# A change to a kernel

A Trainium2 kernel in raw Bass. Each change is traced through the code before it is run; then its result is given, and at the end why.

## The inputs

From the reference program:

~~~python
kernel_name = 'mk_adj_resnorm_d1_adj_512_e4be7f'
_drawn_inputs = setup_inputs
def setup_inputs(seed: int = 0):
    np.random.seed(seed)
    _w = jnp.asarray
    def _rec_inputs():
        import jax
        import jax.numpy as jnp
        _gk = jax.random.key(seed)
        x = 7.22e-05 + 1 * jax.random.normal(jax.random.fold_in(_gk, 1), (16, 1024, 512), jnp.float32)
        _a = jax.random.bernoulli(jax.random.fold_in(_gk, 2), 0.015625, (1024, 1024))
        _a = jnp.logical_or(_a, jnp.swapaxes(_a, -1, -2))
        _a = jnp.logical_or(_a, jnp.eye(1024, dtype=bool))
        _af = _a.astype(jnp.float32)
        adj = _af
        return x, adj
    x, adj = _rec_inputs()
    def _L0_gnn_setup():
        import jax, jax.numpy as jnp
        import numpy as np
        B, N, D = (8, 2048, 512)
        key = jax.random.key(seed)
        k1, k2, k3, k4, k5 = jax.random.split(key, 5)
        neuron_states = jax.random.normal(k1, (B, N, D), dtype=jnp.float32)
        adjacency = jax.random.randint(k2, (N, N), 0, 2).astype(jnp.float32)
        scale = 1.0 / np.sqrt(D)
        Wq = jax.random.normal(k3, (D, D), dtype=jnp.float32) * scale
        Wk = jax.random.normal(k4, (D, D), dtype=jnp.float32) * scale
        Wv = jax.random.normal(k5, (D, D), dtype=jnp.float32) * scale
        return {'neuron_states': neuron_states, 'adjacency': adjacency, 'Wq': Wq, 'Wk': Wk, 'Wv': Wv}
    _L0_gnn_all = _L0_gnn_setup()
    _L0_gnn_in = {k: v for k, v in _L0_gnn_all.items() if k in ('Wq', 'Wk', 'Wv', )}
    del _L0_gnn_all
    return {
        "x": x,
        "adj": adj,
        "L0_gnn_Wq": _L0_gnn_in["Wq"],
        "L0_gnn_Wk": _L0_gnn_in["Wk"],
        "L0_gnn_Wv": _L0_gnn_in["Wv"],
    }
def setup_inputs(seed=0):
    import zlib
    import numpy as np
    out = dict(_drawn_inputs(seed))
    spreads = {}
    factors = {}
    for name, (base, spread) in spreads.items():
        noise = np.random.default_rng([zlib.crc32(name.encode()), seed]).standard_normal(out[name].shape)
        drawn = base * np.exp(spread * noise) if base else spread * noise
        out[name] = jnp.asarray(drawn.astype(out[name].dtype))
    for name, factor in factors.items():
        out[name] = (out[name] * factor).astype(out[name].dtype)
    return out
~~~

## The kernel

This version passes the check below. Parts that the changes do not touch are left out, as marked.

~~~python
from contextlib import ExitStack
import concourse.bass as bass
from concourse import mybir
F32 = mybir.dt.float32
F32R = mybir.dt.float32r
ALU = mybir.AluOpType
ACT = mybir.ActivationFunctionType
AX = mybir.AxisListType
P = 128
BANK = 512
DMA = 16
EPS = 1e-5
X11, X12, X22, S1, S2, S3, S4, X21 = range(8)
B11, B21, B22, T1, T2, T3, T4 = range(7)
LEFT = {1: X11, 2: X12, 3: S4, 4: X22, 5: S1, 6: S2, 7: S3}
RIGHT = {1: B11, 2: B21, 3: B22, 4: T4, 5: T1, 6: T2, 7: T3}
# ... lines 17 to 20 left out
def adjacency_attention_layernorm(nc, x, xT, adj, wq, wk, wvT, a_kept, w_kept, out):
    B, N, D = x.shape
    KD = D // P
    MT = N // P
# ... lines 25 to 30 left out
    COPIES = (P // Q) ** 2
    SQRING = 2
    CRING = 3
    RRING = 4
    with ExitStack() as ctx:
        def sb(name, shape, dt):
            return ctx.enter_context(nc.sbuf_tensor(name, shape, dt))
        def sem(name):
            return ctx.enter_context(nc.semaphore(name))
        x_hi = sb("x_hi", [P, 8, 2, BANK], F32R)
        x_lo = sb("x_lo", [P, 8, 2, BANK], F32R)
        yv = sb("yv", [P, 14 * 2 * BANK], F32R)
        aw = sb("aw", [P, 14 * BANK], F32R)
        rel = sb("rel", [P, MT, N], F32)
        scr = sb("scr", [P, 6, N], F32)
        squares = sb("squares", [P, SQRING, BANK], F32)
        square_sum = sb("square_sum", [P, HALVES, BANK], F32)
        res = sb("res", [P, RRING, D], F32)
        block_sums = sb("block_sums", [P, N // Q], F32)
        quad_sums = sb("quad_sums", [P, MT, P // Q], F32)
        norm2 = sb("norm2", [P, MT], F32)
        rnorm = sb("rnorm", [P, MT], F32)
        minus_half = sb("minus_half", [P, MT], F32)
        stats = sb("stats", [P, 6], F32)
# ... lines 55 to 64 stand in the diff
        a_stored = sem("a_stored")
        w_stored = sem("w_stored")
        a_loaded = sem("a_loaded")
        w_loaded = sem("w_loaded")
        const_set = sem("const_set")
        w_hi_made = sem("w_hi_made")
        w_split = sem("w_split")
# ... lines 72 to 78 stand in the diff
        x_hi_made = sem("x_hi_made")
        x_split = sem("x_split")
        x_sum = sem("x_sum")
        y_done = sem("y_done")
        y_p1 = sem("y_p1")
        y_w = sem("y_w")
        y_q = sem("y_q")
        y_c11 = sem("y_c11")
        y_c12 = sem("y_c12")
        y_c22 = sem("y_c22")
        y_t1 = sem("y_t1")
        y_t2 = sem("y_t2")
        y_t4 = sem("y_t4")
        y_hi_made = [sem(f"y_hi_made{q}") for q in range(7)]
        y_split = [sem(f"y_split{q}") for q in range(7)]
        s_done = sem("s_done")
        s_p1 = sem("s_p1")
        s_u2 = sem("s_u2")
        s_r = sem("s_r")
        s_c22 = sem("s_c22")
        s_c21 = sem("s_c21")
        s_c12 = sem("s_c12")
        s_m11 = sem("s_m11")
# ... lines 102 to 107 left out
        v_hi_made = sem("v_hi_made")
# ... lines 109 to 124 left out
        v_hi = yv[:, 0:8 * BANK].rearrange("p (m e) -> p m e", m=MT)
        v_lo = yv[:, 8 * BANK:16 * BANK].rearrange("p (m e) -> p m e", m=MT)
# ... lines 127 to 135 left out
        x_raw = scr[:, 0:4, :]
# ... lines 137 to 142 left out
        def c11(i):
            return rel[:, i, 0:BANK]
        def c12(i):
            return rel[:, i, BANK:N]
        def c21(i):
            return rel[:, HT + i, 0:BANK]
        def c22(i):
            return rel[:, HT + i, BANK:N]
        y_p1_raw, y_c11_raw, y_b22_raw = [c11(0), c11(1)], [c12(0), c12(1)], [c22(0), c22(1)]
        y_b21_raw, y_t2_raw = [c11(2), c11(3)], [c21(2), c21(3)]
        y_t1_raw, y_t4_raw = [c12(2), c12(3)], [c22(2), c22(3)]
        def adj_of(m, half):
            return scr[:, adj_slot[m], half * BANK:(half + 1) * BANK]
        y_bank = {"a": (bank[0], bank[1]), "b": (bank[2], bank[3]), "c": (bank[4], bank[5])}
        y_into = {1: "a", 2: "a", 3: "a", 4: "b", 5: "b", 6: "c", 7: "c"}
        s_bank = [{"a": (bank[6], bank[7]), "c": (bank[0], bank[1]), "b": (bank[2], bank[3])},
                  {"a": (bank[4], bank[5]), "c": (bank[6], bank[7]), "b": (bank[0], bank[1])}]
        s_into = {1: "a", 2: "a", 3: "b", 5: "b", 4: "c", 6: "c", 7: "c"}
        def v_bank(m):
            return bank[(2 + m) % 8]
# ... lines 163 to 167 left out
        for pair in range(2):
            for block_name in ("m11", "m22", "m21", "m12"):
                square_order += [(block_name, 2 * pair), (block_name, 2 * pair + 1)]
        block_of = {"m11": c11, "m12": c12, "m21": c21, "m22": c22}
        masked_sem = {"m11": s_m11, "m12": s_m12, "m21": s_m21, "m22": s_m22}
# ... lines 173 to 176 left out
        SQUARES = len(square_order)
        xT_v = xT.rearrange("b (k p) n -> b p k n", p=P)
        x_v = x.rearrange("b (t p) d -> b p t d", p=P)
# ... lines 180 to 197 stand in the diff
        @block.sync
        def _(sp):
# ... lines 200 to 224 stand in the diff
            def wait_stored(b, t):
                sp.wait_ge(out_stored[t % RRING], b * (2 * DMA) + (t // RRING + 1) * DMA)
            def batch(b, last):
                sp.wait_ge(x_split, b * 8 + 8)
# ... lines 229 to 234 stand in the diff
                sp.wait_ge(s_m12, b * HT + 2)
                load_adj(7)
                if not last:
                    sp.wait_ge(s_m21, b * HT + HT)
                    sp.wait_ge(s_m22, b * HT + HT)
                    load_x(b + 1)
                    sp.wait_ge(s_m12, b * HT + HT)
                    load_adj(2)
                    load_adj(3)
                    sp.wait_ge(v_done, b * MT + MT)
                    sp.dma_start(aw[:, :].bitcast(F32), a_kept).then_inc(a_loaded, DMA)
                for t in range(MT):
                    store(b, t)
                    if t > 0:
                        wait_stored(b, t - 1)
                        if t - 1 < RRING:
                            load_res(b, t - 1 + RRING)
                        elif not last:
                            load_res(b + 1, t - 1 - RRING)
                wait_stored(b, MT - 1)
                if not last:
                    load_res(b + 1, MT - 1 - RRING)
            with sp.Fori(0, B - 1) as b:
                batch(b, False)
            batch(B - 1, True)
        @block.tensor
        def _(pe):
            def product(bank_ap, pairs, first, ready=None):
                on = not first
                for i, ((l_hi, l_lo), (r_hi, r_lo)) in enumerate(pairs):
                    if ready:
                        pe.wait_ge(*ready[i])
                    pe.matmul(bank_ap, l_hi, r_hi, start=first and i == 0, stop=False, skip_group_check=on)
                    pe.matmul(bank_ap, l_hi, r_lo, start=False, stop=False, skip_group_check=on)
                    mm = pe.matmul(bank_ap, l_lo, r_hi, start=False, stop=i == len(pairs) - 1, skip_group_check=on)
                return mm
            for k in range(KD):
# ... lines 272 to 289 stand in the diff
                        if k == 5:
                            pe.wait_ge(o_taken, b * MT + (2 + j + 1))
                        if k == 6:
                            pe.wait_ge(o_taken, b * MT + (4 + j + 1))
                        if k == 2:
                            pe.wait_ge(y_p1, b * 2 + (j + 1))
                        if k == 4:
                            pe.wait_ge(y_w, b * 2 + (j + 1))
                        if k == 7:
                            pe.wait_ge(y_q, b * 2 + (j + 1))
# ... lines 300 to 306 stand in the diff
            def s_products(b, pair):
                for k in S_ROUNDS:
                    left, right = LEFT[k], RIGHT[k]
                    if pair == 0:
                        pe.wait_ge(y_split[right], b * 2 + 2)
                    for i in (2 * pair, 2 * pair + 1):
                        j = i % 2
                        if k == 1 and pair == 0:
                            pe.wait_ge(o_taken, b * MT + (6 + j + 1))
                        if k == 1 and pair == 1:
                            pe.wait_ge(y_c22, b * 2 + (j + 1))
                        if k == 6 and pair == 0:
                            pe.wait_ge(y_c12, b * 2 + (j + 1))
                        if k == 6 and pair == 1:
                            pe.wait_ge(s_m11, b * HT + (j + 1))
                        if k == 5 and pair == 0:
                            pe.wait_ge(y_split[T3], b * 2 + (j + 1))
                        if k == 5 and pair == 1:
                            pe.wait_ge(s_c21, b * HT + (j + 1))
                        if k == 2:
                            pe.wait_ge(s_p1, b * HT + (i + 1))
                        if k == 7:
                            pe.wait_ge(s_u2, b * HT + (i + 1))
                        if k == 4:
# ... lines 331 to 337 stand in the diff
            def v_products(b):
                pe.wait_ge(w_loaded, b * DMA + DMA)
                for m in range(MT):
                    if m < 2:
                        pe.wait_ge(s_c12, b * HT + (m + 1))
                    elif m < 4:
                        pe.wait_ge(s_m11, b * HT + (m + 1))
                    elif m < 6:
                        pe.wait_ge(s_c21, b * HT + (m - 1))
# ... lines 347 to 353 stand in the diff
            def outputs(b):
                for t in range(MT):
                    c = t % CRING
                    if t < 2:
                        pe.wait_ge(v_split, b * MT + (7 + t))
                    pe.wait_ge(chunk_split, b * MT + (t + 1))
# ... lines 360 to 366 stand in the diff
                y_products(b)
                s_products(b, 0)
                s_products(b, 1)
                v_products(b)
                outputs(b)
            with pe.Fori(0, B) as b:
                batch(b)
# ... lines 374 to 382 stand in the diff
                act.activation(x_hi[:, q, :, :], raw_of[q], ACT.Copy).then_inc(x_hi_made, 1)
            for k in range(KD):
                act.wait_ge(wqk_loaded[k], 2 * DMA)
                act.activation(wq_hi[:, k, :], wq_raw[:, k, :], ACT.Copy).then_inc(w_hi_made, 1)
# ... lines 387 to 440 stand in the diff
                    act.wait_ge(blocks_turned, b * HALVES + (half_of[name] + 1))
                    target = square_sum[:, half_of[name], :]
                else:
# ... lines 444 to 447 left out
            def chunk(b, t):
                if t < CRING:
                    act.wait_ge(s_done, b * S_COUNT + S_COUNT)
                    for masked in (s_m11, s_m22, s_m21, s_m12):
                        act.wait_ge(masked, b * HT + HT)
                else:
                    act.wait_ge(o_done, b * MT + (t - CRING + 1))
# ... lines 455 to 465 stand in the diff
                s_copy(b, 2)
                s_copy(b, 3)
                for name, i in square_order[6:]:
                    square(b, name, i)
                for m in range(MT):
                    v_piece(b, m)
                    if m in (1, 2):
                        chunk(b, m - 1)
                chunk(b, 2)
                if not last:
                    act.wait_ge(v_done, b * MT + MT)
                for t in range(MT):
                    if not last:
                        for q in {0: (X22, X21), 1: (X11, X12), 2: (S1,), 3: (S3,), 4: (S2,), 5: (S4,)}.get(t, ()):
# ... lines 480 to 488 stand in the diff
                dve.wait_ge(x_hi_made, b * 8 + x_place[q])
                dve.tensor_tensor(x_lo[:, q, :, :], raw_of[q], x_hi[:, q, :, :].bitcast(F32),
                                  ALU.subtract).then_inc(x_split, 1)
            for k in range(KD):
                dve.wait_ge(w_hi_made, 2 * k + 1)
                dve.tensor_tensor(wq_lo[:, k, :], wq_raw[:, k, :], wq_hi[:, k, :].bitcast(F32),
                                  ALU.subtract).then_inc(w_split, 1)
                dve.wait_ge(w_hi_made, 2 * k + 2)
                dve.tensor_tensor(wk_lo[:, k, :], wk_raw[:, k, :], wk_hi[:, k, :].bitcast(F32),
# ... lines 498 to 582 stand in the diff
                    dve.tensor_tensor(c21(i), c21(i), adj_of(HT + i, 0), ALU.mult).then_inc(s_m21, 1)
# ... lines 584 to 596 stand in the diff
                dve.tensor_tensor(chunk_lo[t % CRING], rel[:, :, cols(t)], chunk_hi[t % CRING].bitcast(F32),
                                  ALU.subtract).then_inc(chunk_split, 1)
            def norms(b):
# ... lines 600 to 603 left out
                dve.tensor_reduce(block_sums[:, :], squares[:, :, :].rearrange("p h (c q) -> p (h c) q", q=Q),
                                  AX.X, ALU.add).then_inc(blocks_summed, 1)
                dve.wait_ge(blocks_summed, b + 1)
                for to in range(P // Q):
                    for of in range(P // Q):
                        dve.tensor_copy(quad_sums[Q * to:Q * (to + 1), :, of],
                                        block_sums[Q * of:Q * (of + 1), to::P // Q]).then_inc(quads_placed, 1)
                dve.wait_ge(quads_placed, b * COPIES + COPIES)
                dve.tensor_reduce(norm2[:, :], quad_sums[:, :, :], AX.X, ALU.add).then_inc(norm2_made, 1)
            def output(b, t):
                slot = t % RRING
# ... lines 615 to 621 stand in the diff
                dve.drain()
                dve.bn_aggr(mean_var[:, :], stats[:, :]).then_inc(mean_var_made, 1)
                dve.wait_ge(mean_var_made, b * MT + (t + 1))
                dve.tensor_scalar(var_eps[:, :], mean_var[:, 1:2], EPS, None, ALU.add).then_inc(var_made, 1)
            def normalise(b, t):
                slot = t % RRING
# ... lines 628 to 636 stand in the diff
                    if m in (1, 2):
                        chunk(b, m - 1)
                    if m == 3:
                        norms(b)
                chunk(b, 2)
                for t in range(MT):
                    if not last:
                        for q in {0: (X22, X21), 1: (X11, X12), 2: (S1,), 3: (S3,), 4: (S2,), 5: (S4,)}.get(t, ()):
                            x_piece(b + 1, q)
                    output(b, t)
# ... lines 647 to 655 stand in the diff
            pool.sem_inc(o_taken, MT)
            pool.sem_inc(square_added, SQRING)
            pool.sem_inc(blocks_turned, HALVES)
            pool.sem_inc(a_loaded, DMA)
            pool.wait_ge(const_set, 1)
            def x_sum_of(b, q):
                if q == S1:
                    pool.wait_ge(x_split, b * 8 + x_place[X21])
                    pool.tensor_tensor(raw_of[S1], raw_of[X21], raw_of[X22], ALU.add).then_inc(x_sum, 1)
                if q == S3:
                    pool.wait_ge(x_sum, b * 4 + x_sum_place[S1])
                    pool.wait_ge(x_loaded[0], b * DMA + DMA)
                    pool.tensor_tensor(raw_of[S3], raw_of[X11], raw_of[X21], ALU.subtract).then_inc(x_sum, 1)
                if q == S2:
                    pool.wait_ge(x_split, b * 8 + x_place[X11])
                    pool.wait_ge(x_sum, b * 4 + x_sum_place[S3])
                    pool.tensor_tensor(raw_of[S2], raw_of[S1], raw_of[X11], ALU.subtract).then_inc(x_sum, 1)
                if q == S4:
                    pool.wait_ge(x_split, b * 8 + x_place[X12])
                    pool.wait_ge(x_sum, b * 4 + x_sum_place[S2])
# ... lines 676 to 682 stand in the diff
                pool.tensor_tensor(y_t1_raw[j], y_b22_raw[j], y_t2_raw[j], ALU.subtract).then_inc(y_t1, 1)
            def t4_raw(b, j):
                pool.wait_ge(y_c12, b * 2 + (j + 1))
                pool.tensor_tensor(y_t4_raw[j], y_b21_raw[j], y_t2_raw[j], ALU.subtract).then_inc(y_t4, 1)
            def y_lo_piece(b, q, j, source):
                pool.wait_ge(y_hi_made[q], b * 2 + (j + 1))
                pool.tensor_tensor(y_lo[:, q, j, :], source, y_hi[:, q, j, :].bitcast(F32),
                                   ALU.subtract).then_inc(y_split[q], 1)
            def y_blocks(b):
                t1_raw(b, 0)
                t1_raw(b, 1)
                y_lo_piece(b, T1, 0, y_t1_raw[0])
                t4_raw(b, 0)
                y_lo_piece(b, T1, 1, y_t1_raw[1])
                t4_raw(b, 1)
                y_lo_piece(b, T4, 0, y_t4_raw[0])
                y_lo_piece(b, T4, 1, y_t4_raw[1])
            def mask22(b, i):
                pool.wait_ge(adj_loaded[HT + i], b * DMA + DMA)
                pool.wait_ge(s_c22, b * HT + (i + 1))
                pool.tensor_tensor(c22(i), c22(i), adj_of(HT + i, 1), ALU.mult).then_inc(s_m22, 1)
# ... lines 704 to 710 left out
            def s_blocks(b):
                for name, i in square_order:
                    if name == "m22" and i % 2 == 0:
                        mask22(b, i)
                        mask22(b, i + 1)
                    if (name, i) not in firsts:
                        add_square(b, name, i)
# ... lines 718 to 723 left out
            def batch(b, last):
                y_blocks(b)
                s_blocks(b)
                power_norm(b)
                if not last:
                    x_sum_of(b + 1, S1)
                    x_sum_of(b + 1, S3)
                power_var(b, 0)
                if not last:
                    x_sum_of(b + 1, S2)
                power_var(b, 1)
                if not last:
                    x_sum_of(b + 1, S4)
                for t in range(2, MT):
                    power_var(b, t)
# ... lines 739 to 741 left out
def kernel(x, adj, L0_gnn_Wq, L0_gnn_Wk, L0_gnn_Wv):
# ... lines 743 to 758 left out
    w_kept = nc.dram_tensor("w_kept", (P, 8 * BANK), F32).ap()
# ... lines 760 to 763 left out
~~~

## The check

Each version is built for the chip and then run in the instruction-level simulator with its race detector on. The run must end, and the outputs must be finite and agree with the reference within bounds. A version can fail by a data race, a semaphore race, a deadlock, NaN or inf, wrong values, a read of memory that it has not written, or a refusal by the build. The simulator fills memory that was never written with NaN and refuses most reads of bytes that still belong to an earlier tile.

## Change 1, to the kernel above

~~~diff
--- before.py
+++ after.py
@@ -55,10 +55,11 @@
         mean_var = sb("mean_var", [P, 2], F32)
         var_eps = sb("var_eps", [P, 1], F32)
         rstd = sb("rstd", [P, 1], F32)
-        bank = [ctx.enter_context(nc.psum_tensor(f"bank{i}", [P, BANK], F32)) for i in range(8)]
+        banks = ctx.enter_context(nc.psum_tensor("banks", [P, 8, BANK], F32))
+        bank = [banks[:, i, :] for i in range(8)]
         wqk_loaded = [sem(f"wqk_loaded{k}") for k in range(KD)]
         wv_loaded = sem("wv_loaded")
-        x_loaded = [sem(f"x_loaded{d}") for d in range(2)]
+        x_loaded = [sem(f"x_loaded{n}") for n in range(2)]
         adj_loaded = [sem(f"adj_loaded{m}") for m in range(MT)]
         res_loaded = [sem(f"res_loaded{r}") for r in range(RRING)]
         out_stored = [sem(f"out_stored{r}") for r in range(RRING)]
@@ -72,7 +73,6 @@
         wv_hi_made = sem("wv_hi_made")
         wv_split = sem("wv_split")
         a_done = sem("a_done")
-        a_copied = sem("a_copied")
         a_sum = sem("a_sum")
         a_hi_made = sem("a_hi_made")
         a_split = sem("a_split")
@@ -180,18 +180,27 @@
         out_v = out.rearrange("b (t p) d -> b p t d", p=P)
         adj_v = adj.rearrange("(m p) n -> p m n", p=P)
         w_stage = rel[:, :, :].rearrange("p m (a n) -> p (m a) n", n=BANK)
-        wq_raw, wk_raw, wv_raw, a_raw = (w_stage[:, KD * i:KD * (i + 1), :] for i in range(4))
-        split_stage = yv[:, 0:24 * BANK].rearrange("p (i n) -> p i n", n=BANK)
-        wq_hi, wq_lo, wk_hi, wk_lo, wv_hi0, wv_lo0 = (split_stage[:, KD * i:KD * (i + 1), :] for i in range(6))
-        wv_split_stage = yv[:, 16 * BANK:24 * BANK]
+        wq_raw, wv_raw, wk_raw, a_sums = (w_stage[:, KD * i:KD * (i + 1), :] for i in range(4))
+        def staged(first):
+            return yv[:, first * BANK:(first + KD) * BANK].rearrange("p (i n) -> p i n", n=BANK)
+        wq_hi, wv_hi0, wq_lo, wk_hi, wv_lo0, wk_lo = (staged(first) for first in (0, 4, 8, 12, 18, 22))
+        w_kept_v = w_kept.rearrange("p (k n) -> p k n", n=BANK)
         def w_v(w):
             return w.rearrange("(k p) d -> p k d", p=P)
+        A_BANK = 4
         def a_block(d, e):
-            return a_raw[:, 2 * d:2 * d + 2, e * 2 * P:(e + 1) * 2 * P]
-        a_sums = wq_raw.rearrange("p k (h e) -> p (k h) e", h=2)
+            return banks[:, A_BANK + 2 * d:A_BANK + 2 * d + 2, e * 2 * P:(e + 1) * 2 * P]
+        def a_sum_block(i):
+            return a_sums[:, i, :].rearrange("p (d e) -> p d e", d=2)
+        a12_raw = wk_raw[:, 0, :].rearrange("p (d e) -> p d e", d=2)
         a_raw_of = {B11: a_block(0, 0), B21: a_block(1, 0), B22: a_block(1, 1),
-                    T1: a_sums[:, 0:2, :], T2: a_sums[:, 2:4, :], T3: a_sums[:, 4:6, :], T4: a_sums[:, 6:8, :]}
-        A_PIECES = (B11, B21, B22, T1, T3, T2, T4)
+                    T1: a_sum_block(0), T2: a_sum_block(1), T3: a_sum_block(2), T4: a_sum_block(3)}
+        A_PIECES = (B11, T1, B21, T2, T4, T3, B22)
+        A_SUMS = (T1, T3, T2, T4)
+        A_HI = (B11, B21, B22, T1, T2, T4, T3)
+        a_place = {q: i + 1 for i, q in enumerate(A_PIECES)}
+        a_hi_place = {q: i + 1 for i, q in enumerate(A_HI)}
+        a_sum_place = {q: i + 1 for i, q in enumerate(A_SUMS)}
         def cols(i):
             return slice(i * P, (i + 1) * P)
         block = ctx.enter_context(nc.Block())
@@ -200,25 +209,26 @@
             def load_adj(m):
                 sp.dma_start(scr[:, adj_slot[m], :], adj_v[:, m, :]).then_inc(adj_loaded[m], DMA)
             def load_x(b):
-                for d in (1, 0):
-                    sp.dma_start(x_raw[:, 2 * d:2 * d + 2, :], xT_v[b, :, 2 * d:2 * d + 2, :]).then_inc(x_loaded[d], DMA)
+                for n in (1, 0):
+                    rows = slice(n * BANK, (n + 1) * BANK)
+                    sp.dma_start(x_raw[:, :, rows], xT_v[b, :, :, rows]).then_inc(x_loaded[n], DMA)
             def load_res(b, t):
                 sp.dma_start(res[:, t % RRING, :], x_v[b, :, t, :]).then_inc(res_loaded[t % RRING], DMA)
             for k in range(KD):
                 sp.dma_start(wq_raw[:, k, :], w_v(wq)[:, k, :]).then_inc(wqk_loaded[k], DMA)
                 sp.dma_start(wk_raw[:, k, :], w_v(wk)[:, k, :]).then_inc(wqk_loaded[k], DMA)
             load_x(0)
-            sp.dma_start(wv_raw, w_v(wvT)).then_inc(wv_loaded, DMA)
+            for h in range(2):
+                sp.dma_start(wv_raw[:, 2 * h:2 * h + 2, :], w_v(wvT)[:, 2 * h:2 * h + 2, :]).then_inc(wv_loaded, DMA)
             load_adj(2)
             load_adj(3)
             for t in range(RRING):
                 load_res(0, t)
-            sp.wait_ge(wv_split, KD)
-            sp.dma_start(w_kept, wv_split_stage.bitcast(F32)).then_inc(w_stored, DMA)
+            sp.wait_ge(wv_split, 2)
+            sp.dma_start(w_kept_v[:, 0:KD, :], wv_hi0.bitcast(F32)).then_inc(w_stored, DMA)
+            sp.dma_start(w_kept_v[:, KD:2 * KD, :], wv_lo0.bitcast(F32)).then_inc(w_stored, DMA)
             sp.wait_ge(a_split, 7)
             sp.dma_start(a_kept, aw[:, :].bitcast(F32)).then_inc(a_stored, DMA)
-            sp.wait_ge(w_stored, DMA)
-            sp.wait_ge(a_stored, DMA)
             def store(b, t):
                 sp.wait_ge(normed, b * MT + (t + 1))
                 sp.dma_start(out_v[b, :, t, :], res[:, t % RRING, :]).then_inc(out_stored[t % RRING], DMA)
@@ -229,6 +239,8 @@
                 for m in (0, 1, 4, 5):
                     load_adj(m)
                 sp.wait_ge(y_done, b * Y_COUNT + Y_COUNT)
+                sp.wait_ge(w_stored, 2 * DMA)
+                sp.wait_ge(a_stored, DMA)
                 sp.dma_start(aw[:, 0:8 * BANK].bitcast(F32), w_kept).then_inc(w_loaded, DMA)
                 sp.wait_ge(s_m12, b * HT + 1)
                 load_adj(6)
@@ -272,18 +284,20 @@
                 pe.wait_ge(w_split, 2 * k + 2)
                 for j in range(KD):
                     l_hi, l_lo = wq_hi[:, k, cols(j)], wq_lo[:, k, cols(j)]
-                    pe.matmul(bank[j][:], l_hi, wk_hi[:, k, :], start=(k == 0), stop=False)
-                    pe.matmul(bank[j][:], l_hi, wk_lo[:, k, :], start=False, stop=False)
-                    mm = pe.matmul(bank[j][:], l_lo, wk_hi[:, k, :], start=False, stop=(k == KD - 1))
+                    into = bank[A_BANK + j]
+                    pe.matmul(into, l_hi, wk_hi[:, k, :], start=(k == 0), stop=False)
+                    pe.matmul(into, l_hi, wk_lo[:, k, :], start=False, stop=False)
+                    mm = pe.matmul(into, l_lo, wk_hi[:, k, :], start=False, stop=(k == KD - 1))
                     if k == KD - 1:
                         mm.then_inc(a_done, 1)
-            pe.wait_ge(a_split, 7)
-            pe.wait_ge(wv_split, KD)
             def y_products(b):
                 pe.wait_ge(a_loaded, b * DMA + DMA)
                 for k in Y_ROUNDS:
                     left, right = LEFT[k], RIGHT[k]
                     pe.wait_ge(x_split, b * 8 + x_place[left])
+                    pe.wait_ge(a_split, a_place[right])
+                    if k == 6:
+                        pe.wait_ge(a_sum, a_sum_place[T3])
                     for j in range(2):
                         if k == 1:
                             pe.wait_ge(o_taken, b * MT + (0 + j + 1))
@@ -300,7 +314,7 @@
                         if k == 3:
                             pe.wait_ge(y_c11, b * 2 + (j + 1))
                             pe.wait_ge(y_split[B11], b * 2 + (j + 1))
-                        product(y_bank[y_into[k]][j][:],
+                        product(y_bank[y_into[k]][j],
                                 [((a_hi[:, right, d, cols(j)], a_lo[:, right, d, cols(j)]),
                                   (x_hi[:, left, d, :], x_lo[:, left, d, :])) for d in range(2)],
                                 k in (1, 5, 6, 3)).then_inc(y_done, 1)
@@ -331,7 +345,7 @@
                             pe.wait_ge(s_r, b * HT + (i + 1))
                         if k == 3:
                             pe.wait_ge(s_c22, b * HT + (i + 1))
-                        product(s_bank[pair][s_into[k]][j][:],
+                        product(s_bank[pair][s_into[k]][j],
                                 [((x_hi[:, left, d, cols(i)], x_lo[:, left, d, cols(i)]),
                                   (y_hi[:, right, d, :], y_lo[:, right, d, :])) for d in range(2)],
                                 k in (1, 6, 5)).then_inc(s_done, 1)
@@ -347,7 +361,7 @@
                     else:
                         pe.wait_ge(s_c12, b * HT + (m - 3))
                     blocks = (X11, X12) if m < HT else (X21, X22)
-                    product(v_bank(m)[:],
+                    product(v_bank(m),
                             [((x_hi[:, blocks[k // 2], k % 2, cols(m % HT)], x_lo[:, blocks[k // 2], k % 2, cols(m % HT)]),
                               (wv_hi[:, k, :], wv_lo[:, k, :])) for k in range(KD)],
                             True).then_inc(v_done, 1)
@@ -360,7 +374,7 @@
                     ready = None
                     if t == 0:
                         ready = [(v_split, b * MT + (m + 1)) for m in range(MT)]
-                    product(bank[t][:],
+                    product(bank[t],
                             [((chunk_hi[c][:, m, :], chunk_lo[c][:, m, :]), (v_hi[:, m, :], v_lo[:, m, :]))
                              for m in range(MT)], True, ready).then_inc(o_done, 1)
             def batch(b):
@@ -374,9 +388,9 @@
         @block.scalar
         def _(act):
             def x_piece(b, q):
-                if q in (X22, X12):
+                if q in (X22, X21):
                     act.wait_ge(x_loaded[1], b * DMA + DMA)
-                elif q in (X21, X11):
+                elif q in (X11, X12):
                     act.wait_ge(x_loaded[0], b * DMA + DMA)
                 else:
                     act.wait_ge(x_sum, b * 4 + x_sum_place[q])
@@ -387,54 +401,59 @@
                 act.activation(wk_hi[:, k, :], wk_raw[:, k, :], ACT.Copy).then_inc(w_hi_made, 1)
             for q in (X22, X21, X11, X12):
                 x_piece(0, q)
-            for j in range(KD):
-                act.wait_ge(a_done, j + 1)
-                act.activation(a_raw[:, j, :], bank[j][:], ACT.Copy).then_inc(a_copied, 1)
-            for i, q in enumerate(A_PIECES):
-                if q in (T1, T2, T3, T4):
-                    act.wait_ge(a_sum, {T1: 1, T3: 2, T2: 3, T4: 4}[q])
+            def wv_hi_piece(h):
+                act.wait_ge(wv_loaded, 2 * DMA)
+                act.activation(wv_hi0[:, 2 * h:2 * h + 2, :], wv_raw[:, 2 * h:2 * h + 2, :], ACT.Copy).then_inc(wv_hi_made, 1)
+            def a_hi_piece(q):
+                if q in A_SUMS:
+                    act.wait_ge(a_sum, a_sum_place[q])
                 else:
-                    act.wait_ge(a_copied, KD)
+                    act.wait_ge(a_done, 2 if q == B11 else KD)
                 act.activation(a_hi[:, q, :, :], a_raw_of[q], ACT.Copy).then_inc(a_hi_made, 1)
-            for q in (S1, S3):
-                x_piece(0, q)
-            act.wait_ge(wv_loaded, DMA)
-            for k in range(KD):
-                act.activation(wv_hi0[:, k, :], wv_raw[:, k, :], ACT.Copy).then_inc(wv_hi_made, 1)
-            for q in (S2, S4):
-                x_piece(0, q)
-            act.wait_ge(w_stored, DMA)
+            x_piece(0, S1)
+            wv_hi_piece(0)
+            wv_hi_piece(1)
+            act.wait_ge(a_done, 2)
+            act.activation(a12_raw, a_block(0, 1), ACT.Copy)
+            for q in (B11, B21, B22, T1):
+                a_hi_piece(q)
+            x_piece(0, S3)
+            a_hi_piece(T2)
             def y_hi_piece(b, q, j, source):
                 act.activation(y_hi[:, q, j, :], source, ACT.Copy).then_inc(y_hi_made[q], 1)
-            def y_blocks(b):
+            def y_first(b):
                 for j in range(2):
                     act.wait_ge(y_done, y_count(b, 1, j))
-                    act.activation(y_p1_raw[j], y_bank["a"][j][:], ACT.Copy).then_inc(y_p1, 1)
+                    act.activation(y_p1_raw[j], y_bank["a"][j], ACT.Copy).then_inc(y_p1, 1)
+            def y_blocks(b, first):
                 for j in range(2):
                     act.wait_ge(y_done, y_count(b, 2, j))
-                    act.activation(y_c11_raw[j], y_bank["a"][j][:], ACT.Copy).then_inc(y_c11, 1)
-                    y_hi_piece(b, B11, j, y_bank["a"][j][:])
+                    act.activation(y_c11_raw[j], y_bank["a"][j], ACT.Copy).then_inc(y_c11, 1)
+                    y_hi_piece(b, B11, j, y_bank["a"][j])
                 for j in range(2):
                     act.wait_ge(y_done, y_count(b, 4, j))
-                    y_hi_piece(b, T3, j, y_bank["b"][j][:])
+                    y_hi_piece(b, T3, j, y_bank["b"][j])
                 for j in range(2):
                     act.wait_ge(y_t2, b * 2 + (j + 1))
                     y_hi_piece(b, T2, j, y_t2_raw[j])
+                if first:
+                    act.wait_ge(w_stored, 2 * DMA)
                 for j in range(2):
                     act.wait_ge(y_c22, b * 2 + (j + 1))
                     y_hi_piece(b, B22, j, y_b22_raw[j])
                 for j in range(2):
-                    act.wait_ge(y_t1, b * 2 + (j + 1))
-                    y_hi_piece(b, T1, j, y_t1_raw[j])
                     act.wait_ge(y_c12, b * 2 + (j + 1))
                     y_hi_piece(b, B21, j, y_b21_raw[j])
+            def y_t1_block(b, j):
+                act.wait_ge(y_t1, b * 2 + (j + 1))
+                y_hi_piece(b, T1, j, y_t1_raw[j])
             def y_last_block(b):
                 for j in range(2):
                     act.wait_ge(y_t4, b * 2 + (j + 1))
                     y_hi_piece(b, T4, j, y_t4_raw[j])
             def s_copy(b, i):
                 act.wait_ge(s_done, s_count(b, 1, i))
-                act.activation(c21(i), s_bank[i // 2]["a"][i % 2][:], ACT.Copy).then_inc(s_p1, 1)
+                act.activation(c21(i), s_bank[i // 2]["a"][i % 2], ACT.Copy).then_inc(s_p1, 1)
             def square(b, name, i):
                 act.wait_ge(masked_sem[name], b * HT + (i + 1))
                 if (name, i) in firsts:
@@ -455,11 +474,15 @@
                 act.activation(chunk_hi[t % CRING], rel[:, :, cols(t)], ACT.Copy).then_inc(chunk_hi_made, 1)
             def v_piece(b, m):
                 act.wait_ge(v_done, b * MT + (m + 1))
-                act.activation(v_hi[:, m, :], v_bank(m)[:], ACT.Copy).then_inc(v_hi_made, 1)
-            def batch(b, last):
-                y_blocks(b)
+                act.activation(v_hi[:, m, :], v_bank(m), ACT.Copy).then_inc(v_hi_made, 1)
+            def batch(b, first, last):
+                if not first:
+                    y_first(b)
+                y_blocks(b, first)
                 s_copy(b, 0)
+                y_t1_block(b, 0)
                 s_copy(b, 1)
+                y_t1_block(b, 1)
                 y_last_block(b)
                 for name, i in square_order[0:6]:
                     square(b, name, i)
@@ -480,9 +503,15 @@
                             x_piece(b + 1, q)
                     if t + CRING < MT:
                         chunk(b, t + CRING)
-            with act.Fori(0, B - 1) as b:
-                batch(b, False)
-            batch(B - 1, True)
+            y_first(0)
+            x_piece(0, S2)
+            for q in (T4, T3):
+                a_hi_piece(q)
+            x_piece(0, S4)
+            batch(0, True, False)
+            with act.Fori(1, B - 1) as b:
+                batch(b, False, False)
+            batch(B - 1, False, True)
         @block.vector
         def _(dve):
             def x_piece(b, q):
@@ -498,85 +527,100 @@
                                   ALU.subtract).then_inc(w_split, 1)
             for q in (X22, X21, X11, X12):
                 x_piece(0, q)
-            dve.wait_ge(a_copied, KD)
-            dve.tensor_tensor(a_raw_of[T1], a_block(0, 1), a_block(0, 0), ALU.subtract).then_inc(a_sum, 1)
-            dve.tensor_tensor(a_raw_of[T3], a_block(1, 1), a_block(0, 1), ALU.subtract).then_inc(a_sum, 1)
-            dve.wait_ge(a_sum, 1)
-            dve.tensor_tensor(a_raw_of[T2], a_block(1, 1), a_raw_of[T1], ALU.subtract).then_inc(a_sum, 1)
-            dve.wait_ge(a_sum, 3)
-            dve.tensor_tensor(a_raw_of[T4], a_raw_of[T2], a_block(1, 0), ALU.subtract).then_inc(a_sum, 1)
-            for i, q in enumerate(A_PIECES):
-                dve.wait_ge(a_hi_made, i + 1)
+            def a_sum_of(q):
+                if q == T1:
+                    dve.wait_ge(a_hi_made, a_hi_place[B11])
+                    dve.tensor_tensor(a_raw_of[T1], a12_raw, a_block(0, 0), ALU.subtract).then_inc(a_sum, 1)
+                if q == T3:
+                    dve.wait_ge(a_hi_made, a_hi_place[B22])
+                    dve.tensor_tensor(a_raw_of[T3], a_block(1, 1), a12_raw, ALU.subtract).then_inc(a_sum, 1)
+                if q == T2:
+                    dve.wait_ge(a_sum, a_sum_place[T1])
+                    dve.tensor_tensor(a_raw_of[T2], a_block(1, 1), a_raw_of[T1], ALU.subtract).then_inc(a_sum, 1)
                 if q == T4:
-                    dve.wait_ge(a_sum, 4)
+                    dve.wait_ge(a_sum, a_sum_place[T2])
+                    dve.tensor_tensor(a_raw_of[T4], a_raw_of[T2], a_block(1, 0), ALU.subtract).then_inc(a_sum, 1)
+            def a_lo_piece(q):
+                dve.wait_ge(a_hi_made, a_hi_place[q])
                 dve.tensor_tensor(a_lo[:, q, :, :], a_raw_of[q], a_hi[:, q, :, :].bitcast(F32),
                                   ALU.subtract).then_inc(a_split, 1)
-            for q in (S1, S3):
-                x_piece(0, q)
-            for k in range(KD):
-                dve.wait_ge(wv_hi_made, k + 1)
-                dve.tensor_tensor(wv_lo0[:, k, :], wv_raw[:, k, :], wv_hi0[:, k, :].bitcast(F32),
-                                  ALU.subtract).then_inc(wv_split, 1)
-            for q in (S2, S4):
-                x_piece(0, q)
-            dve.wait_ge(w_stored, DMA)
+            x_piece(0, S1)
+            a_sum_of(T1)
+            a_lo_piece(B11)
+            a_sum_of(T3)
+            a_lo_piece(T1)
+            a_sum_of(T2)
+            a_lo_piece(B21)
+            a_sum_of(T4)
+            a_lo_piece(T2)
+            x_piece(0, S3)
+            x_piece(0, S2)
             def y_lo_piece(b, q, j, source):
                 dve.wait_ge(y_hi_made[q], b * 2 + (j + 1))
                 dve.tensor_tensor(y_lo[:, q, j, :], source, y_hi[:, q, j, :].bitcast(F32),
                                   ALU.subtract).then_inc(y_split[q], 1)
-            def y_blocks(b):
-                a, bb, c = y_bank["a"], y_bank["b"], y_bank["c"]
+            def y_first(b):
+                bb = y_bank["b"]
                 for j in range(2):
                     dve.wait_ge(y_p1, b * 2 + (j + 1))
                     dve.wait_ge(y_done, y_count(b, 5, j))
-                    dve.tensor_tensor(y_b22_raw[j], bb[j][:], y_p1_raw[j], ALU.add).then_inc(y_w, 1)
-                for j in range(2):
-                    y_lo_piece(b, B11, j, a[j][:])
+                    dve.tensor_tensor(y_b22_raw[j], bb[j], y_p1_raw[j], ALU.add).then_inc(y_w, 1)
+            def y_blocks(b, first):
+                a, bb, c = y_bank["a"], y_bank["b"], y_bank["c"]
+                for j in range(2):
+                    y_lo_piece(b, B11, j, a[j])
+                if first:
+                    dve.wait_ge(wv_split, 2)
+                    dve.wait_ge(a_split, 7)
                 for j in range(2):
                     dve.wait_ge(y_w, b * 2 + (j + 1))
                     dve.wait_ge(y_done, y_count(b, 6, j))
-                    dve.tensor_tensor(y_b21_raw[j], c[j][:], y_b22_raw[j], ALU.add).then_inc(y_q, 1)
+                    dve.tensor_tensor(y_b21_raw[j], c[j], y_b22_raw[j], ALU.add).then_inc(y_q, 1)
                 for j in range(2):
                     dve.wait_ge(y_c11, b * 2 + (j + 1))
                     dve.wait_ge(y_hi_made[T3], b * 2 + (j + 1))
-                    dve.tensor_tensor(y_t2_raw[j], bb[j][:], y_c11_raw[j], ALU.add).then_inc(y_t2, 1)
-                    y_lo_piece(b, T3, j, bb[j][:])
+                    dve.tensor_tensor(y_t2_raw[j], bb[j], y_c11_raw[j], ALU.add).then_inc(y_t2, 1)
+                    y_lo_piece(b, T3, j, bb[j])
                 for j in range(2):
                     y_lo_piece(b, T2, j, y_t2_raw[j])
                 for j in range(2):
                     dve.wait_ge(y_done, y_count(b, 7, j))
-                    dve.tensor_tensor(y_b22_raw[j], c[j][:], y_b22_raw[j], ALU.add).then_inc(y_c22, 1)
-                for j in range(2):
-                    y_lo_piece(b, B22, j, y_b22_raw[j])
+                    dve.tensor_tensor(y_b22_raw[j], c[j], y_b22_raw[j], ALU.add).then_inc(y_c22, 1)
                 for j in range(2):
                     dve.wait_ge(y_q, b * 2 + (j + 1))
                     dve.wait_ge(y_done, y_count(b, 3, j))
-                    dve.tensor_tensor(y_b21_raw[j], a[j][:], y_b21_raw[j], ALU.add).then_inc(y_c12, 1)
+                    dve.tensor_tensor(y_b21_raw[j], a[j], y_b21_raw[j], ALU.add).then_inc(y_c12, 1)
                 for j in range(2):
                     y_lo_piece(b, B21, j, y_b21_raw[j])
-            def s_blocks(b, pair):
+            def s_blocks(b, pair, first=False):
                 a, bb, c = (s_bank[pair][n] for n in ("a", "b", "c"))
                 tiles = (2 * pair, 2 * pair + 1)
                 for i in tiles:
                     dve.wait_ge(s_p1, b * HT + (i + 1))
                     dve.wait_ge(s_done, s_count(b, 6, i))
-                    dve.tensor_tensor(c12(i), c[i % 2][:], c21(i), ALU.add).then_inc(s_u2, 1)
+                    dve.tensor_tensor(c12(i), c[i % 2], c21(i), ALU.add).then_inc(s_u2, 1)
+                if pair == 0:
+                    if first:
+                        dve.wait_ge(w_stored, 2 * DMA)
+                    for j in range(2):
+                        y_lo_piece(b, B22, j, y_b22_raw[j])
                 for i in tiles:
                     dve.wait_ge(adj_loaded[i], b * DMA + DMA)
                     dve.wait_ge(s_done, s_count(b, 2, i))
-                    dve.tensor_tensor(c11(i), a[i % 2][:], adj_of(i, 0), ALU.mult).then_inc(s_m11, 1)
+                    dve.tensor_tensor(c11(i), a[i % 2], adj_of(i, 0), ALU.mult).then_inc(s_m11, 1)
                 for i in tiles:
                     if pair == 0:
                         dve.wait_ge(y_t1, b * 2 + (i + 1))
+                        dve.wait_ge(y_split[B22], b * 2 + (i + 1))
                     dve.wait_ge(s_done, s_count(b, 7, i))
-                    dve.tensor_tensor(c22(i), c[i % 2][:], c21(i), ALU.add).then_inc(s_r, 1)
+                    dve.tensor_tensor(c22(i), c[i % 2], c21(i), ALU.add).then_inc(s_r, 1)
                 for i in tiles:
                     dve.wait_ge(s_r, b * HT + (i + 1))
                     dve.wait_ge(s_done, s_count(b, 5, i))
-                    dve.tensor_tensor(c22(i), bb[i % 2][:], c22(i), ALU.add).then_inc(s_c22, 1)
+                    dve.tensor_tensor(c22(i), bb[i % 2], c22(i), ALU.add).then_inc(s_c22, 1)
                 for i in tiles:
                     dve.wait_ge(s_done, s_count(b, 4, i))
-                    dve.tensor_tensor(c21(i), c[i % 2][:], c21(i), ALU.add).then_inc(s_c21, 1)
+                    dve.tensor_tensor(c21(i), c[i % 2], c21(i), ALU.add).then_inc(s_c21, 1)
                 for i in tiles:
                     dve.wait_ge(adj_loaded[HT + i], b * DMA + DMA)
                     dve.wait_ge(s_c21, b * HT + (i + 1))
@@ -584,13 +628,13 @@
                 for i in tiles:
                     dve.wait_ge(s_u2, b * HT + (i + 1))
                     dve.wait_ge(s_done, s_count(b, 3, i))
-                    dve.tensor_tensor(c12(i), bb[i % 2][:], c12(i), ALU.add).then_inc(s_c12, 1)
+                    dve.tensor_tensor(c12(i), bb[i % 2], c12(i), ALU.add).then_inc(s_c12, 1)
                 for i in tiles:
                     dve.wait_ge(s_c12, b * HT + (i + 1))
                     dve.tensor_tensor(c12(i), c12(i), adj_of(i, 1), ALU.mult).then_inc(s_m12, 1)
             def v_piece(b, m):
                 dve.wait_ge(v_hi_made, b * MT + (m + 1))
-                dve.tensor_tensor(v_lo[:, m, :], v_bank(m)[:], v_hi[:, m, :].bitcast(F32),
+                dve.tensor_tensor(v_lo[:, m, :], v_bank(m), v_hi[:, m, :].bitcast(F32),
                                   ALU.subtract).then_inc(v_split, 1)
             def chunk(b, t):
                 dve.wait_ge(chunk_hi_made, b * MT + (t + 1))
@@ -615,7 +659,7 @@
                 dve.wait_ge(res_loaded[slot], b * (2 * DMA) + (t // RRING + 1) * DMA)
                 dve.wait_ge(rnorm_made, b + 1)
                 dve.wait_ge(o_done, b * MT + (t + 1))
-                dve.scalar_tensor_tensor(out=res[:, slot, :], in0=bank[t][:], scalar=rnorm[:, t:t + 1],
+                dve.scalar_tensor_tensor(out=res[:, slot, :], in0=bank[t], scalar=rnorm[:, t:t + 1],
                                          in1=res[:, slot, :], op0=ALU.mult, op1=ALU.add).then_inc(o_taken, 1)
                 dve.wait_ge(o_taken, b * MT + (t + 1 + MT))
                 dve.bn_stats(stats[:, :], res[:, slot, :])
@@ -628,9 +672,11 @@
                 dve.wait_ge(rstd_made, b * MT + (t + 1))
                 dve.tensor_scalar(res[:, slot, :], res[:, slot, :], mean_var[:, 0:1], rstd[:, 0:1],
                                   ALU.subtract, ALU.mult).then_inc(normed, 1)
-            def batch(b, last):
-                y_blocks(b)
-                s_blocks(b, 0)
+            def batch(b, first, last):
+                if not first:
+                    y_first(b)
+                y_blocks(b, first)
+                s_blocks(b, 0, first)
                 s_blocks(b, 1)
                 for m in range(MT):
                     v_piece(b, m)
@@ -647,9 +693,14 @@
                     if t + CRING < MT:
                         chunk(b, t + CRING)
                     normalise(b, t)
-            with dve.Fori(0, B - 1) as b:
-                batch(b, False)
-            batch(B - 1, True)
+            y_first(0)
+            for q in (T4, T3, B22):
+                a_lo_piece(q)
+            x_piece(0, S4)
+            batch(0, True, False)
+            with dve.Fori(1, B - 1) as b:
+                batch(b, False, False)
+            batch(B - 1, False, True)
         @block.gpsimd
         def _(pool):
             pool.memset(minus_half[:, :], -0.5).then_inc(const_set, 1)
@@ -676,7 +727,11 @@
                     pool.tensor_tensor(raw_of[S4], raw_of[X12], raw_of[S2], ALU.subtract).then_inc(x_sum, 1)
             for q in X_SUMS:
                 x_sum_of(0, q)
-            pool.wait_ge(w_stored, DMA)
+            for h in range(2):
+                pool.wait_ge(wv_hi_made, h + 1)
+                pool.tensor_tensor(wv_lo0[:, 2 * h:2 * h + 2, :], wv_raw[:, 2 * h:2 * h + 2, :],
+                                   wv_hi0[:, 2 * h:2 * h + 2, :].bitcast(F32), ALU.subtract).then_inc(wv_split, 1)
+            pool.wait_ge(w_stored, 2 * DMA)
             def t1_raw(b, j):
                 pool.wait_ge(y_t2, b * 2 + (j + 1))
                 pool.wait_ge(y_c22, b * 2 + (j + 1))
~~~

### Trace

1. Inventory, in diff order.
 - PSUM becomes one tensor `banks` [P, 8, 512], with `bank[i]` as views. `a_copied` goes.
 - Weight staging is renumbered in `rel` and `yv`, and the A blocks are read straight from PSUM banks 4 to 7.
 - SP splits x by column half, splits wv into two DMAs and `w_kept` into two stores, and moves the `w_stored`/`a_stored` waits into the batch.
 - PE sends A to banks 4 to 7 and waits on `a_split`/`a_sum` per Y round.
 - ACT and DVE interleave their preambles with `y_first(0)`. T1 hi moves after `s_copy`, and B22 lo moves into `s_blocks`.
 - Loops on ACT and DVE start at 1. Pool makes `wv_lo0`.

2. PSUM tensor. 8 x 512 x 4 = 16 KiB per partition, exactly PSUM, and each view starts on a 2 KiB boundary, so every matmul stays in one bank. A fills banks 4, 5, 6, 7, each with its own start at k=0. Legal.

3. Operands. The Trainium skill's page "PSUM — Partial Sum Buffer" lets a VectorE instruction take one tensor input from PSUM at most. T1 is `a12_raw` (SBUF) minus `a_block(0, 0)`; T3 is PSUM minus `a12_raw`; T2 is PSUM minus SBUF; T4 is SBUF minus PSUM. The lo pieces of B11, B21 and B22 pair PSUM with `a_hi`. Each has one. The `wv_lo0` subtraction on Pool touches only SBUF.

4. Who writes `a12_raw`? The ACT copy carries no increment. It waits `a_done` 2, so banks 4 and 5 are finished. DVE's T1 waits `a_hi_made` 1, posted by the next ACT instruction but for no other work between. Could the copy be unfinished? The skill's TensorE page calls ACT strict FIFO, and the B11 activation that posts the count stands behind the copy in that queue. That page words this for the queue rather than for write landing, so a small doubt stays. The slot is wk_raw k=0 (`rel` slot 8), whose DVE reader precedes `w_split`, PE, `a_done`.

5. Orders of the counted semaphores. ACT hi runs B11, B21, B22, T1, T2, T4, T3, as `A_HI`. DVE sums run T1, T3, T2, T4, as `A_SUMS`. DVE lo runs B11, T1, B21, T2, T4, T3, B22, as `A_PIECES`. All places hold.

6. Does Y overwrite A in PSUM? `Y_ROUNDS` is left out. Rounds 6 and 7 use banks 4 and 5, and round 6 is the one that starts the bank. It waits `a_split` 4 and `a_sum` 2: B11 lo, the T1 sum and all ACT reads of those banks are done. Banks 6 and 7 are next written by S round 1, behind Y round 3, which waits `a_split` 7 (B22 lo, last reader). Closed.

7. Engine against engine in one bank. ACT reads 4 and 5 (a12, B11), then 6 and 7 (B21, B22). DVE touches 4 and 5 only after `a_hi_made` 1, and 6 and 7 only after 3. ACT's later A pieces come from SBUF. PE's Y rounds other than 6 and 7 (step 6) use banks 0 to 3. No shared bank at one time.

8. `rel` slots: wq 0-3, wv 4-7, wk 8-11, sums 12-15. Y raws: p1 0, 2; c11 1, 3; b22 9, 11; b21 4, 6; t2 12, 14; t1 5, 7; t4 13, 15.
 - p1, c11 and b22 fall on wq and wk, consumed before A was done.
 - b21 over wv: DVE waits `wv_split` 2, which follows Pool and ACT reads.
 - t2 over the T1 and T3 sums: DVE waits `a_split` 7 first.
 - t4 is written by Pool after `y_c12`, which DVE posts behind that same wait; t1 by Pool after `w_stored`.
 - `c21(0)` over a12: after PE's `a_sum` 2. All ordered.

9. `yv` staging: wq_hi 0-3, wv_hi 4-7, wq_lo 8-11, wk_hi 12-15, wv_lo 18-21, wk_lo 22-25; disjoint. The definitions of `y_hi`/`y_lo` are left out. With 14 x 2 slots the natural halves put B22 at 4-5 and 18-19, T1 at 6-7 and 20-21. ACT waits `w_stored` 2 * DMA before B22 hi, DVE before B22 lo, Pool before T1 lo. The other pieces land on weight operands that PE has finished with.

10. x halves. `v_products` pairs rows below HT with X11, X12 and k//2, so the column half n=1 is X21, X22. ACT waits `x_loaded[1]` for those and `[0]` for X11, X12. Pool's S3 read of X11 keeps `x_loaded[0]`; S1 has `x_split` of X21. The piece order X22, X21, X11, X12, S1, S3, S2, S4 is unchanged on both engines.

11. DMA counts. `wv_loaded` and `w_stored` each get 32, and every wait asks 32, the full sum. SP waits `w_stored` 32 and `a_stored` 16 before it overwrites `aw` and reads `w_kept`; the reload of `a_kept` comes later. Hi lands in w_kept rows 0-3, lo in 4-7, the old order.

12. Deadlock in the preamble? Y round 1 needs X11, `a_split` 1. ACT then does `y_first(0)`, S2, T4, T3, S4. DVE reaches x S2 after T2 lo and S3; ACT's S2 needs only Y round 1 and Pool's S2 sum. DVE's `y_first(0)` needs round 5: S1, T1, both ready. Then T4, T3, B22, S4 follow ACT. SP's `a_split` 7 needs nothing that SP has yet to issue. DVE's `wv_split` wait needs Pool, past its x sums, and ACT's wv pieces, done early. No cycle.

13. Moved B22 lo and T1 hi. DVE does u2 (needs `s_p1`, S round 6), then B22 lo, whose hi stands earlier on ACT. `s_r` overwrites slots 9 and 11 and waits `y_t1` and `y_split[B22]` i+1. ACT's `s_copy(0)` needs S round 1, free of T1 (right operand B11); T1 then feeds round 5. S round 6 needs T2. `S_ROUNDS` is left out, but DVE's order 6, 2, 7, 5, 4, 3 fits. Pair 1's u2 into `c12(2)` follows pair 0's round 5, hence `y_split[T1]`. No wait loops back.

14. Loops. B=16: batch 0, `Fori(1, 15)`, batch 15, the same sixteen. `a_split` and `a_sum` thresholds are constants never cleared, so later batches pass.

15. Forecast: no fault met on the printed lines. The riskiest access is DVE's T1 sum reading `a12_raw`, closed by `dve.wait_ge(a_hi_made, a_hi_place[B11])` behind an in-order ACT queue. Second is B22/T1 over staged wv, closed by the `w_stored` waits. A pass is expected, with residual risk of a race.

Verdict before the run: it passes the check (chance of passing: 85 in 100).

### Result

The version passed the check. It also gave the right result on a Trainium2 chip.

## Why change 1 passed

A near version failed with a data race:

~~~text
PsumBankConflict: PSUM bank conflict (core 0): DVE READ(banks) and the earlier Activation READ(banks) both use PSUM bank 4, partitions 0-31, and nothing orders them: the earlier instruction is Activation instruction #17 and engine DVE is only synchronized with Activation instructions through #16.
Prior Instruction I-1031 : ACT Activation wait:S[a_done]>=2 out=[dt.float32r@aw_set:[[7168, 128], [1, 512]]] in=[dt.float32@banks_set+2048:[[4096, 128], [512, 2], [1, 256]], 0, 1, 0] func=ActivationFunctionType.Copy  update:S[a_hi_made]++1
[cut]
~~~

From that version to this one (the hunks that bear on the fault; 4 others are left out):

~~~diff
--- before.py
+++ after.py
@@ -199,5 +198,7 @@
         A_PIECES = (B11, T1, B21, T2, T4, T3, B22)
         A_SUMS = (T1, T3, T2, T4)
+        A_HI = (B11, B21, B22, T1, T2, T4, T3)
         a_place = {q: i + 1 for i, q in enumerate(A_PIECES)}
+        a_hi_place = {q: i + 1 for i, q in enumerate(A_HI)}
         a_sum_place = {q: i + 1 for i, q in enumerate(A_SUMS)}
         def cols(i):
@@ -414,6 +415,6 @@
             wv_hi_piece(1)
             act.wait_ge(a_done, 2)
-            act.activation(a12_raw, a_block(0, 1), ACT.Copy).then_inc(a12_copied, 1)
-            for q in (B11, T1, B21):
+            act.activation(a12_raw, a_block(0, 1), ACT.Copy)
+            for q in (B11, B21, B22, T1):
                 a_hi_piece(q)
             x_piece(0, S3)
@@ -505,5 +506,5 @@
             y_first(0)
             x_piece(0, S2)
-            for q in (T4, T3, B22):
+            for q in (T4, T3):
                 a_hi_piece(q)
             x_piece(0, S4)
@@ -529,8 +530,8 @@
             def a_sum_of(q):
                 if q == T1:
-                    dve.wait_ge(a12_copied, 1)
+                    dve.wait_ge(a_hi_made, a_hi_place[B11])
                     dve.tensor_tensor(a_raw_of[T1], a12_raw, a_block(0, 0), ALU.subtract).then_inc(a_sum, 1)
                 if q == T3:
-                    dve.wait_ge(a_done, KD)
+                    dve.wait_ge(a_hi_made, a_hi_place[B22])
                     dve.tensor_tensor(a_raw_of[T3], a_block(1, 1), a12_raw, ALU.subtract).then_inc(a_sum, 1)
                 if q == T2:
~~~

The easiest place to break is DVE's first read of the A product in PSUM. T1's sum reads `a_block(0, 0)` in banks 4 and 5, and ACT's B11 piece reads the same block. Both only read, yet the skill page on PSUM counts read against read in one bank and quadrant as a collision.

`dve.wait_ge(a_hi_made, a_hi_place[B11])` keeps it right. ACT's B11 activation posts that count, so T1 starts after it. The unsignalled copy into `a12_raw` stands ahead of B11 in ACT's strict FIFO queue, and the checker accepts the B11 count as covering it.

The near version waited on `a12_copied`. Its message has DVE synchronized through Activation #16, likely that copy, while #17 reads `banks_set+2048`, the start of bank 4, writes `aw_set` and updates `a_hi_made`. That is the B11 piece. The DVE side is likely T1's sum.

T3 had the same gap over banks 6 and 7. It waited only `a_done`, with B21 and B22 pieces still to run on ACT (not run to a message). Now B22 is third in `A_HI`, and T3 waits `a_hi_place[B22]`, which is 3. The deciding rule is the message's and the skill page's: two engines in one bank and quadrant must be ordered.

The trace in hindsight. The forecast was right. Step 7 decided it: DVE enters banks 4 and 5 after `a_hi_made` 1 and banks 6 and 7 after 3, which matches B11 first and B22 third in `A_HI`. Step 15 named the right wait, though for `a12_raw` rather than for the bank that the near run failed on. The pass settles step 4's doubt for the checker: the copy without an increment is covered by the next activation's count. The chip run gave the right result. Steps 6, 9 and 13 leaned on left-out `Y_ROUNDS`, on left-out `y_hi`/`y_lo` views and on `S_ROUNDS`; step 9's slots are a guess from the size of `yv`.

To carry over. When a change makes two engines read a matmul result straight from PSUM instead of from an SBUF copy, check that every pair of their reads in one bank is ordered, reads against reads included, and that the wait names the last such read and not an earlier one.
